# A change to a kernel

A Trainium2 kernel in raw Bass. Each change is traced through the code before it is run; then its result is given, and at the end why.

## The inputs

From the reference program:

~~~python
kernel_name = 'mk_recurrent_d2_jaxref_r8_12aa4e'
~~~

The reference program's inputs, by name, type and shape:

~~~text
L0_attn_x: float32 [1, 2048, 128]
L0_attn_Wq: float32 [128, 128]
L0_attn_bq: float32 [128]
L0_attn_Wk: float32 [128, 32]
L0_attn_bk: float32 [32]
L0_attn_Wv: float32 [128, 32]
L0_attn_bv: float32 [32]
L0_attn_ln_g: float32 [128]
L0_attn_ln_b: float32 [128]
L0_attn_Wo: float32 [128, 128]
L0_attn_bo: float32 [128]
L0_ffn_gate_W: float32 [128, 8]
L0_ffn_W1: float32 [8, 128, 64]
L0_ffn_b1: float32 [8, 64]
L0_ffn_W2: float32 [8, 64, 128]
L0_ffn_b2: float32 [8, 128]
L0_ffn_Ws1: float32 [128, 64]
L0_ffn_bs1: float32 [64]
L0_ffn_Ws2: float32 [64, 128]
L0_ffn_bs2: float32 [128]
L0_ffn_route_scale: float32 []
L1_attn_Wq: float32 [128, 128]
L1_attn_bq: float32 [128]
L1_attn_Wk: float32 [128, 128]
L1_attn_bk: float32 [128]
L1_attn_Wv: float32 [128, 128]
L1_attn_bv: float32 [128]
L1_attn_Wo: float32 [128, 128]
L1_attn_bo: float32 [128]
L1_ffn_router_w: float32 [64, 128]
L1_ffn_w_gate: float32 [64, 128, 96]
L1_ffn_w_up: float32 [64, 128, 96]
L1_ffn_w_down: float32 [64, 96, 128]
L1_ffn_ws_gate_up: float32 [128, 192]
L1_ffn_ws_down: float32 [96, 128]
~~~

## The kernel

This version passes the check below. Parts that the changes do not touch are left out, as marked.

~~~python
import numpy as np
import concourse.bass as bass
from concourse import mybir
from contextlib import ExitStack
FP32 = mybir.dt.float32
BF16 = mybir.dt.bfloat16
I32 = mybir.dt.int32
U32 = mybir.dt.uint32
ALU = mybir.AluOpType
ACT = mybir.ActivationFunctionType
AX = mybir.AxisListType
P = 128
T = 2048
D = 128
NT = T // P
CH = 512
NC = T // CH
TPC = CH // P
H = 16
HD = D // H
# ... lines 21 to 23 left out
VW = HD + 1
E0, F0 = 8, 64
E1, F1, TOPK, CAP = 64, 96, 8, 64
NJ = E1 // 2
JB = 4
ROUNDS = CAP // 8
EPT = P // 8
QPR = E1 // EPT
# ... lines 32 to 38 left out
YAT_TOP = 1.1
YAT_A = 2.1 * 2.1
YAT_B = 2 * 2.1 - YAT_TOP
IN_SHAPES = {
    "x": (T, D), "Wq0": (D, D), "bq0": (1, D), "Wk0": (D, KV0 * HD), "bk0": (1, KV0 * HD),
    "Wv0": (D, KV0 * HD), "bv0": (1, KV0 * HD), "ln_g": (D, 1), "ln_b": (D, 1), "Wo0": (D, D), "bo0": (1, D),
    "gate_W": (D, E0), "W1": (D, E0 * F0), "b1": (P, E0 // 2), "W2": (P, E0 // 2 * D), "b2": (E0, D),
    "Ws1": (D, F0), "bs1": (F0, 1), "Ws2": (F0, D), "bs2": (1, D), "route_scale": (1, 1),
    "Wq1": (D, D), "bq1": (1, D), "Wk1": (D, D), "bk1": (1, D), "Wv1": (D, D), "bv1": (1, D),
# ... lines 48 to 54 stand in the diff
            return ctx.enter_context(nc.sbuf_tensor(name, shape, dt))
        def sem(name):
            return ctx.enter_context(nc.semaphore(name))
        bank = [ctx.enter_context(nc.psum_tensor(f"bank{i}", [P, CH], FP32)) for i in range(4)]
# ... lines 59 to 61 left out
        XNT = sb("XNT", [P, T])
        QFT = sb("QFT", [P, H // 2, T], BF16)
        KFT = sb("KFT", [P, H // 2, T], BF16)
        Q32 = sb("Q32", [P, NT, D])
        K32 = sb("K32", [P, NT, D])
        VA = sb("VA", [P, NT, H * VW + 32 - VW])
        WORK = sb("WORK", [P, 2, HPG * 2 * CH])
        SG = sb("SG", [P, NT, D])
        AO = Q32
        ident = sb("ident", [P, P])
# ... lines 72 to 78 left out
        first_row = sb("first_row", [P, P])
        ones_col = sb("ones_col", [P, 1])
        iota = sb("iota", [P, T])
# ... lines 82 to 100 left out
        wsgu, wsd = sb("wsgu", [D, 2 * F1]), sb("wsd", [F1, D])
        wgu0 = sb("wgu0", [D, 2 * 2 * JB * F1])
        G32 = sb("G32", [P, H * VW])
        GC = sb("GC", [1, H * VW])
# ... lines 105 to 130 left out
        LROW = iota[:, 0:H * V2].rearrange("p (h n) -> p h n", h=H)
        LG, RP, MK, EX = (work[:, T + i * NT * E1:T + (i + 1) * NT * E1].rearrange("p (t e) -> p t e", t=NT) for i in range(4))
        MX8 = sb("MX8", [P, NT, 8])
        SC = work[0:E1, NJ * (D + E1):NJ * (D + E1) + T]
        IOD = work[0:E1, 0:T]
        TK = sb("TK", [E1, CAP])
        TOK = sb("TOK", [P, NJ])
        IDX = sb("IDX", [P, NJ], I32)
# ... lines 139 to 160 stand in the diff
            "x_in", "weights_in", "consts", "selectors", "dve_step", "pool_step", "out_stored",
            "moe_rows_out", "linear_out", "linear_in")
# ... lines 163 to 168 stand in the diff
                "var_ready", "std_ready", "xn_ready", "xnT_psum", "xnT_ready", "proj_psum", "even_evac", "odd_evac",
                "staged", "dup_staged", "featT_psum", "qfeat_evac", "kfeat_evac",
                "scores", "probs", "sums", "sums_evac", "sumsT", "ao_ready", "lnT_psum", "lnT_ready",
                "y_psum", "y_used", "x_done")}
            for i in range(2)]
        F = sems("gates_psum", "sig_ready", "gates_ready", "gateT_psum", "gateT_ready", "h_psum", "h_act",
# ... lines 175 to 188 stand in the diff
        NJB = NJ // JB
        WEIGHTS = [
            (wqkv0[:, 0:D], ins["Wq0"]), (wqkv0[:, D:D + 32], ins["Wk0"]), (wqkv0[:, D + 32:D + 64], ins["Wv0"]),
            (gate_w[:], ins["gate_W"]), (rscale[:], ins["route_scale"].to_broadcast([P, 1])),
            (w1[:], ins["W1"]), (b1[:], ins["b1"]), (w2[:].rearrange("p m d -> p (m d)"), ins["W2"]),
            (ws1[:], ins["Ws1"]), (bs1[:], ins["bs1"]), (ws2[:], ins["Ws2"]),
            (ln_g[:], ins["ln_g"]), (ln_b[:], ins["ln_b"]), (wo[0][:], ins["Wo0"]),
            (wqkv1[:, 0:D], ins["Wq1"]), (wqkv1[:, D:2 * D], ins["Wk1"]), (wqkv1[:, 2 * D:3 * D], ins["Wv1"]),
            (wo[1][:], ins["Wo1"]), (router[:], ins["router"]),
            (wsgu[:], ins["ws_gate_up"]), (wsd[:], ins["ws_down"]),
# ... lines 199 to 222 left out
                  ("logits", 3), ("values", 3))
        NPC = len(PIECES)
        def maxima_after(n, piece):
# ... lines 226 to 233 stand in the diff
        block = ctx.enter_context(nc.Block())
        @block.sync
        def _(sp):
            for c in range(NC):
                sp.dma_start(X[:, c * TPC:(c + 1) * TPC, :], x_rows[:, c * TPC:(c + 1) * TPC, :]).then_inc(x_in[c], 16)
            for dst, src in WEIGHTS:
                sp.dma_start(dst, src).then_inc(S["weights_in"], 16)
            sp.wait_ge(S["consts"], 1)
            for dst, src in BIASES:
                sp.dma_start(dst, src).then_inc(S["weights_in"], 16)
            sp.wait_ge(L[1]["xn_ready"], NC)
# ... lines 245 to 250 stand in the diff
                for h in range(2):
                    sp.dma_start(wgu[b % len(wgu)][:, 0, h], wg_v[:, h, b * JB:(b + 1) * JB, :]).then_inc(gu_in[b % len(wgu)], 16)
                    sp.dma_start(wgu[b % len(wgu)][:, 1, h], wu_v[:, h, b * JB:(b + 1) * JB, :]).then_inc(gu_in[b % len(wgu)], 16)
                if b >= len(wdn):
# ... lines 255 to 267 stand in the diff
                sp.dma_start(out_rows[:, c * TPC:(c + 1) * TPC, :], X[:, c * TPC:(c + 1) * TPC, :]).then_inc(S["out_stored"], 16)
            sp.wait_ge(S["out_stored"], 16 * NC)
        @block.gpsimd
        def _(pool):
            n_pool = [0]
            def step(ins_):
                n_pool[0] += 1
                ins_.then_inc(S["pool_step"], 1)
                pool.wait_ge(S["pool_step"], n_pool[0])
            for m in (bqkv0, b2, bs2, bo[0], bqkv1, bo[1], identb, first_row):
# ... lines 278 to 280 left out
            for m in (ident, identb):
                last = pool.affine_select(out=m[:], in_=m[:], compare_op=ALU.not_equal, fill=1.0, base=0,
                                          pattern=[[-1, P]], channel_multiplier=1)
# ... lines 284 to 289 left out
            pool.affine_select(out=gs, in_=gs, compare_op=ALU.not_equal, fill=1.0, base=0,
                               pattern=[[-1, E0], [0, F0]], channel_multiplier=1).then_inc(S["consts"], 1)
# ... lines 292 to 300 left out
            pool.affine_select(out=mask_qk[:], in_=mask_qk[:], compare_op=ALU.is_ge, fill=MASKED, base=0,
                               pattern=[[-1, P]], channel_multiplier=1)
            pool.affine_select(out=mask_kq[:], in_=mask_kq[:], compare_op=ALU.is_ge, fill=MASKED, base=0,
                               pattern=[[1, P]], channel_multiplier=-1).then_inc(S["consts"], 1)
            def gather_selectors():
                for q in range(QPR):
                    step(pool.affine_select(out=expert_row[:], in_=expert_row[:], compare_op=ALU.not_equal, fill=1.0, base=-EPT * q,
                                            pattern=[[-1, EPT], [0, 8]], channel_multiplier=1))
                pool.affine_select(out=expert_tile[:], in_=expert_tile[:], compare_op=ALU.is_ge, fill=0.0, base=0,
                                   pattern=[[-EPT, QPR]], channel_multiplier=1)
                step(pool.affine_select(out=row_expert[:], in_=row_expert[:], compare_op=ALU.is_ge, fill=0.0, base=0,
                                        pattern=[[-8, EPT]], channel_multiplier=1))
                pool.affine_select(out=expert_tile[:], in_=expert_tile[:], compare_op=ALU.is_ge, fill=0.0, base=EPT - 1,
# ... lines 314 to 319 stand in the diff
            def init_stage(l):
                if l == 1:
                    pool.wait_ge(R["xbT_psum"], NJB)
                    pool.wait_ge(R["ws_ready"], 1)
                qv = QF.rearrange("p b t (h n) -> p (b t h) n", n=64)
                kv = KF.rearrange("p b t (h n) -> p (b t h) n", n=64)
                for v in (qv, kv):
                    pool.memset(v[:, :, 0:8], 0.0)
                    step(pool.memset(v[:, :, 56:64], 0.0))
                nk = H if l else KV0
                if l == 0:
                    for b in range(2):
                        last = pool.memset(KF[:, b, :, 0:nk * 64].rearrange("p t (h n) -> p t h n", n=64)[:, :, :, 0:2], 1.0)
                else:
                    pool.memset(kv[:, :, 0:3], 1.0)
                    parts, rest = [], np.float32(YAT_TOP)
                    for _ in range(3):
                        bits = np.frombuffer(np.float32(rest).tobytes(), np.uint32)[0]
                        part = np.frombuffer(np.uint32(bits & 0xFFFF0000).tobytes(), np.float32)[0]
                        parts.append(float(part))
                        rest = np.float32(rest - part)
                    for i, v in enumerate(parts):
                        last = pool.memset(qv[:, :, i:i + 1], v)
                last.then_inc(L[l]["dup_staged"], 1)
# ... lines 344 to 355 left out
            init_stage(0)
            for c in range(NC):
                duplicates(0, c)
            pool.wait_ge(F["h_act"], H_STEPS)
            pool.iota(iota[:], pattern=[[1, T]], base=0, channel_multiplier=0,
# ... lines 361 to 366 stand in the diff
                for j in range(r * QPR, (r + 1) * QPR):
                    pool.indirect_dma_start(
# ... lines 369 to 385 stand in the diff
            def pair_matrices(h):
                if h >= 1:
                    pool.wait_ge(Y["matrices"], h)
                if h >= 2:
                    pool.wait_ge(Y["sums"], NC * MP * (h - 1))
                V3 = VA[:, :, h * VW:(h + 1) * VW].rearrange("p (m b) j -> p m b j", b=2)
                K3 = K32[:, :, h * HD:(h + 1) * HD].rearrange("p (m b) i -> p m b i", b=2)
                m_ = MM[:, h % 2].rearrange("p m (i j) -> p m i j", j=VW)
                t_ = MT.rearrange("p m (i j) -> p m i j", j=VW)
                for b, dst in ((0, m_), (1, t_)):
                    pool.tensor_tensor(dst[:, :, 0:HD, :], V3[:, :, b, :].unsqueeze(2).to_broadcast([P, MP, HD, VW]),
# ... lines 397 to 399 left out
                pool.tensor_tensor(MM[:, h % 2], MM[:, h % 2], MT, ALU.add).then_inc(Y["matrices"], 1)
            def combine(i):
                h, c = divmod(i, NC)
                pool.wait_ge(Y["sumsT_evac"], i + 1)
                t_ = TT[:, i % 2, :].rearrange("p (q i j) -> p q i j", q=TPC, j=VW)
                step(pool.tensor_tensor(TT[:, i % 2, :].rearrange("p (q n) -> p q n", n=V2), TT[:, i % 2, :].rearrange("p (q n) -> p q n", n=V2),
                                        LROW[:, h, :].unsqueeze(1).to_broadcast([P, TPC, V2]), ALU.add))
                step(pool.tensor_tensor(t_[:, :, 0:HD], t_[:, :, 0:HD],
                                        Q32[:, c * TPC:(c + 1) * TPC, h * HD:(h + 1) * HD].unsqueeze(3).to_broadcast([P, TPC, HD, VW]),
                                        ALU.mult))
                step(pool.tensor_tensor(t_[:, :, 0:4], t_[:, :, 0:4], t_[:, :, 4:8], ALU.add))
                step(pool.tensor_tensor(t_[:, :, 0:2], t_[:, :, 0:2], t_[:, :, 2:4], ALU.add))
                step(pool.tensor_tensor(t_[:, :, 0], t_[:, :, 0], t_[:, :, 1], ALU.add))
# ... lines 413 to 422 stand in the diff
        def _(act):
            def norm(l):
                act.wait_ge(L[l]["var_ready"], 1)
                act.activation(nrm[:, 1, 0:NT], nrm[:, 0, 0:NT], ACT.Sqrt).then_inc(L[l]["std_ready"], 1)
                for c in range(NC):
                    act.wait_ge(L[l]["xnT_psum"], c + 1)
                    act.copy(XNT[:, c * CH:(c + 1) * CH], bank[c % 2][:]).then_inc(L[l]["xnT_ready"], 1)
# ... lines 430 to 437 left out
            def evacuate_features(l, c):
                for t in range(c * TPC, (c + 1) * TPC):
                    act.wait_ge(L[l]["featT_psum"], t + 1)
                    src = pair_bank[t % 2][:, 0, :].bitcast(BF16).rearrange("p (a n) -> p a n", n=P)
                    act.copy(QFT[:, :, t * P:(t + 1) * P], src).then_inc(L[l]["qfeat_evac"], 1)
            def duplicates(c):
# ... lines 444 to 446 left out
                act.copy(q[:, :, 32:40], q[:, :, 8:16]).then_inc(N1["dup_queries"], 1)
# ... lines 448 to 454 left out
            for c in range(NC):
                act.wait_ge(F["gateT_psum"], c + 1)
                act.copy(gateT[0:E0, c * CH:(c + 1) * CH], bank[c % 2][0:E0, :]).then_inc(F["gateT_ready"], 1)
            def ffn_out(c):
                i = down_step(c)
                act.wait_ge(F["h_psum"], i + 1)
                act.copy(SG[:, c * TPC:(c + 1) * TPC, :], bank[i % 2][:].rearrange("p (t n) -> p t n", n=D)).then_inc(F["h_act"], 1)
# ... lines 462 to 472 left out
            def m_rows(n):
# ... lines 474 to 476 left out
                act.copy(QFT[0:2, 2 * g:2 * g + 2, c * CH:(c + 1) * CH], src[0:2]).then_inc(M["m_rows_a"], 1)
# ... lines 478 to 491 left out
            def end_layer(l):
                for c in range(NC):
# ... lines 494 to 497 left out
                    else:
                        act.copy(XNT[:, c * CH:(c + 1) * CH], bank[c % 2][:]).then_inc(L[l]["lnT_ready"], 1)
            act.wait_ge(L[0]["ao_ready"], len(STEPS))
            act.activation(SG[:], SG[:], ACT.Silu).then_inc(F["ffn_silu"], 1)
# ... lines 502 to 505 left out
            for b in range(2):
                act.wait_ge(R["logits_psum"], b + 1)
                act.copy(LG[:, 8 * b:8 * b + 8, :], bank[b][:].rearrange("p (t e) -> p t e", e=E1)).then_inc(R["logits_evac"], 1)
# ... lines 509 to 513 left out
            def shared_silu(c):
                act.wait_ge(R["sh_psum"], c + 1)
                if c >= 2:
                    act.wait_ge(R["sh_ready"], c - 1)
                act.activation(HH[:, c % 2, :], pair_bank[c % 2][0:F1, 0, :], ACT.Silu).then_inc(R["sh_silu"], 1)
# ... lines 519 to 521 left out
            for b in range(NJB):
                act.wait_ge(R["xbT_psum"], b + 1)
                act.copy(XBT[:, b * JB:(b + 1) * JB, :].rearrange("p j n -> p (j n)"), bank[2 + b % 2][:]).then_inc(R["xbT_ready"], 1)
            shared_silu(2)
            shared_silu(3)
            act.wait_ge(N1["qk_sq"], 1)
            act.activation(nrm[:, 1, :], nrm[:, 0, :], ACT.Sqrt).then_inc(N1["qk_norm"], 1)
            for b in range(NJB):
                act.wait_ge(R["gu_psum"], b + 1)
                if b < 2:
                    act.wait_ge(R["sh_ready"], NC)
                else:
                    act.wait_ge(R["h_ready"], b - 1)
# ... lines 535 to 544 stand in the diff
                    duplicates(c + 2)
            act.preload_act_table_set("natural_log_exp_and_others")
            def evacuate_pair_sums(i):
                act.wait_ge(Y["sums"], MP * (i + 1))
                if i >= 2:
                    act.wait_ge(Y["sumsT"], i - 1)
                act.copy(TS[:, i % 2, :], bank[i % 2][0:V2, :]).then_inc(Y["sums_evac"], 1)
            def evacuate_transposed(i):
# ... lines 553 to 555 left out
                act.copy(TT[:, i % 2, :], bank[2 + i % 2][:, 0:TPC * V2]).then_inc(Y["sumsT_evac"], 1)
            NB = NU // UB
            BPI = MP // UB
            for b in range(NB + 3):
# ... lines 560 to 565 left out
                done = b - 2
                if done >= 0 and done % BPI == BPI - 1:
                    evacuate_pair_sums(done // BPI)
                done = b - 4
# ... lines 570 to 575 stand in the diff
            n_dve = [0]
            def step(ins_):
                n_dve[0] += 1
                ins_.then_inc(S["dve_step"], 1)
                dve.wait_ge(S["dve_step"], n_dve[0])
            def inverse_std(l, ready_sem, ready_value, first):
# ... lines 582 to 584 left out
            def refine(n, add):
# ... lines 586 to 599 left out
            def layernorm(l, src, dst, var_sem, std_wait, done_sem):
                step(dve.tensor_scalar(nrm[:, 0, 0:NT], mv[:, :, 1], LN_EPS, None, ALU.add))
                dve.sem_inc(var_sem, 1)
# ... lines 603 to 617 left out
            def split_features(l, nk, c):
                ts = slice(c * TPC, (c + 1) * TPC)
# ... lines 620 to 637 left out
            def evacuate_kfeatures(l, nk, c):
                for t in range(c * TPC, (c + 1) * TPC):
                    dve.wait_ge(L[l]["featT_psum"], t + 1)
                    src = pair_bank[t % 2][:, 1, :].bitcast(BF16)[:, 0:nk * 64].rearrange("p (a n) -> p a n", n=P)
                    if l == 0:
                        dve.tensor_copy(KFT[0:64, 0:nk:2, t * P:(t + 1) * P], src[0:64])
                        dve.tensor_copy(KFT[64:128, 1:nk:2, t * P:(t + 1) * P], src[64:128]).then_inc(L[l]["kfeat_evac"], 1)
                    else:
                        dve.tensor_copy(KFT[:, 0:nk // 2, t * P:(t + 1) * P], src).then_inc(L[l]["kfeat_evac"], 1)
# ... lines 647 to 666 left out
            dve.tensor_tensor(gatew[:], small[:, :, 16:24],
                              nrm[:, 1, 0:NT].unsqueeze(2).to_broadcast([P, NT, E0]), ALU.mult).then_inc(F["gates_ready"], 1)
            for c in range(NC):
                for m in range(NM - 1):
# ... lines 671 to 673 left out
                    dve.tensor_tensor(HT(c, m), HT(c, m), bank[2 + i % 2][:], ALU.mult).then_inc(F["h_gated"], 1)
# ... lines 675 to 686 left out
            def minus_max(n):
# ... lines 688 to 697 left out
                dve.tensor_tensor(hi[:, :, :, 1], m3, hi[:, :, :, 0], ALU.subtract).then_inc(M["minus_max"], 1)
                dve.wait_ge(M["mT_psum"], n + 1)
                src = bank[3][:, :].bitcast(BF16).rearrange("p (a n) -> p a n", n=CH)
                dve.tensor_copy(QFT[64:66, 2 * g:2 * g + 2, c * CH:(c + 1) * CH], src[64:66]).then_inc(M["m_rows_b"], 1)
# ... lines 702 to 706 left out
            def normalize(l, n):
# ... lines 708 to 717 left out
                dve.tensor_tensor(dst, src[:, :, :, 0:HD], den.unsqueeze(3).to_broadcast([P, TPC, HPG, HD]),
                                  ALU.mult).then_inc(L[l]["ao_ready"], 1)
# ... lines 720 to 734 left out
            def add_branches(l, stride):
                for t in range(NT):
                    dve.wait_ge(L[l]["y_psum"], t + 1)
                    dve.tensor_tensor(AO[:, t, :], bank[2 + t % 2][:, 0:D], SG[:, t, :], ALU.mult).then_inc(L[l]["y_used"], 1)
# ... lines 739 to 754 left out
            def squares():
                dve.wait_ge(L[1]["even_evac"], NT)
                for i, src in enumerate(flat):
                    for c in range(NC):
                        at = i * n1 + c * TPC * H
                        step(dve.tensor_tensor(SQ, src[:, c * CH:(c + 1) * CH], src[:, c * CH:(c + 1) * CH], ALU.mult))
                        step(dve.tensor_reduce(nrm[:, 0, at:at + TPC * H], SQ.rearrange("p (a n) -> p a n", n=HD), axis=AX.X, op=ALU.add))
                dve.sem_inc(N1["qk_sq"], 1)
            def scale_queries_keys():
                for i, (src, sign) in enumerate(zip(flat, (1.0, -1.0))):
                    s3 = src.rearrange("p (a n) -> p a n", n=HD)
# ... lines 766 to 771 stand in the diff
            step(last)
            for t in range(NT):
                last = dve.match_replace(RP[:, t, :], MX8[:, t, :], LG[:, t, :], -3e38)
            step(last)
            dve.tensor_tensor(EX, LG, MX8[:, :, 0:1].to_broadcast([P, NT, E1]), ALU.subtract).then_inc(R["shifted"], 1)
            step(dve.tensor_tensor(MK, LG, RP, ALU.not_equal))
            dve.wait_ge(R["exp_ready"], 1)
            step(dve.tensor_tensor(EX, EX, MK, ALU.mult))
            step(dve.tensor_reduce(nrm[:, 0, 0:NT], EX, axis=AX.X, op=ALU.add))
            step(dve.reciprocal(nrm[:, 1, 0:NT], nrm[:, 0, 0:NT]))
            dve.tensor_tensor(EX, EX, nrm[:, 1, 0:NT].unsqueeze(2).to_broadcast([P, NT, E1]), ALU.mult).then_inc(R["route_ready"], 1)
# ... lines 783 to 789 left out
            def round_indices(r):
                dve.wait_ge(R["slotT_psum"], r + 1)
                cols = slice(r * QPR, (r + 1) * QPR)
                step(dve.tensor_scalar(TOK[:, cols], bank[r % 2][:, 0:QPR], -1.0, float(T), ALU.mult, ALU.add))
                dve.tensor_scalar(IDX[:, cols], TOK[:, cols], float(T - 1), None, ALU.min).then_inc(R["idx_ready"], 1)
            for r in range(ROUNDS):
                step(dve.max(TK[:, 8 * r:8 * r + 8], SC))
                dve.tensor_tensor(AR[:, r % 2], TK[:, 8 * r:8 * r + 8].unsqueeze(1).to_broadcast([E1, EPT, 8]), expert_row[:],
                                  ALU.mult).then_inc(R["slots_ready"], 1)
                if r < ROUNDS - 1:
                    step(dve.match_replace(SC, TK[:, 8 * r:8 * r + 8], SC, 0.0))
                if r >= 1:
                    round_indices(r - 1)
            round_indices(ROUNDS - 1)
            for c in range(NC):
                if c == 2:
                    squares()
# ... lines 807 to 814 stand in the diff
                last = dve.tensor_tensor(WSEL[:, :, q], GX[:, q:NJ:QPR, D + q * EPT:D + (q + 1) * EPT],
                                         row_expert[:].unsqueeze(1).to_broadcast([P, ROUNDS, EPT]), ALU.mult)
            last.then_inc(R["wsel_ready"], 1)
            dve.wait_ge(R["wT_psum"], 1)
            dve.tensor_copy(WT[:], bank[1][0:E1, 0:CAP]).then_inc(R["wT_ready"], 1)
            dve.wait_ge(R["ws_psum"], 1)
            step(dve.tensor_copy(WS[:], bank[1][:, CAP:CAP + NJ]))
            dve.sem_inc(R["ws_ready"], 1)
            for b in range(NJB):
                dve.wait_ge(R["silu_ready"], b + 1)
                if b >= 2:
                    dve.wait_ge(R["y_psum"], b - 1)
# ... lines 827 to 833 stand in the diff
                    dve.wait_ge(N1["qk_norm"], 1)
# ... lines 835 to 853 stand in the diff
                    split_features(1, H, c + 2)
            for u in range(NU):
                dve.wait_ge(Y["distances"], u + 1)
# ... lines 857 to 860 left out
                dve.tensor_tensor(PW[:, (u // UB) % NPW, u % UB, :], pair_bank[u % 2][:, 0, :], UCOPY[:, u % 2, :],
                                  ALU.mult).then_inc(Y["product"], 1)
            dve.wait_ge(Y["combined"], NU // MP)
            step(dve.tensor_scalar(DEN, DEN, 1e-6, None, ALU.add))
# ... lines 865 to 870 stand in the diff
            def transpose_tiles(src, c, dst):
                for i in range(TPC):
                    last = pe.transpose(dst[:, i * P:(i + 1) * P], src[:, c * TPC + i, :], ident[:])
# ... lines 874 to 880 left out
            def project(l, w, b, n):
                pe.wait_ge(L[l]["xnT_ready"], NC)
                for t in range(NT):
# ... lines 884 to 889 left out
                    pe.matmul(o[:, 0:n], first_row[:], b[:], start=False, stop=True).then_inc(L[l]["proj_psum"], 1)
            def features(l, nk, chunk):
                for t in range(chunk * TPC, (chunk + 1) * TPC):
                    pe.wait_ge(L[l]["dup_staged"], t // TPC + 2)
                    if l == 1:
                        pe.wait_ge(N1["dup_queries"], t // TPC + 1)
# ... lines 896 to 1060 left out
            def end_layer(l, w, b):
# ... lines 1062 to 1069 left out
                for t in range(NT):
# ... lines 1071 to 1075 left out
                    pe.matmul(o, first_row[:], b[:], start=False, stop=True).then_inc(L[l]["y_psum"], 1)
# ... lines 1077 to 1085 left out
            pe.wait_ge(R["route_ready"], 1)
# ... lines 1087 to 1092 left out
            def shared(c):
                if c < 2:
                    pe.wait_ge(L[1]["even_evac"], NT)
                else:
                    pe.wait_ge(R["sh_ready"], c - 1)
# ... lines 1098 to 1100 left out
                last.then_inc(R["sh_psum"], 1)
# ... lines 1102 to 1104 left out
            for r in range(ROUNDS + 2):
                if r < ROUNDS:
                    pe.wait_ge(S["selectors"], 1)
                    pe.wait_ge(R["slots_ready"], r + 1)
                    if r >= 2:
                        pe.wait_ge(R["idx_ready"], r - 1)
                    pe.matmul(bank[r % 2][:, 0:QPR], AR[:, r % 2].rearrange("p a s -> p (a s)"), expert_tile[:],
                              start=True, stop=True).then_inc(R["slotT_psum"], 1)
                b = r - 2
                if b >= 0:
                    pe.wait_ge(gathered[b], 16 * QPR)
                    if b >= 2:
                        pe.wait_ge(R["xbT_ready"], b - 1)
# ... lines 1118 to 1129 stand in the diff
            last.then_inc(R["wT_psum"], 1)
            pe.wait_ge(R["wT_ready"], 1)
# ... lines 1132 to 1143 stand in the diff
            def gate_up(b):
                pe.wait_ge(R["xbT_ready"], NJB)
                pe.wait_ge(gu_in[b % len(wgu)], 64 * (b // len(wgu) + 1))
                if b >= 2:
                    pe.wait_ge(R["h_ready"], b - 1)
                for which in range(2):
                    for i in range(JB):
                        for half in range(2):
                            last = pe.matmul(pair_bank[b % 2][0:F1, which, i * P + half * CAP:i * P + (half + 1) * CAP],
                                             wgu[b % len(wgu)][:, which, half, i, :],
                                             expert_rows(half * NJ + b * JB + i), start=True, stop=True)
                last.then_inc(R["gu_psum"], 1)
            def expert_down(b):
                pe.wait_ge(R["h_ready"], b + 1)
                pe.wait_ge(dn_in[b % len(wdn)], 32 * (b // len(wdn) + 1))
                if b >= 2:
                    pe.wait_ge(R["y_weighted"], b - 1)
                for i in range(JB):
                    for half in range(2):
                        last = pe.matmul(bank[2 + b % 2][64 * half:64 * half + 64, i * D:(i + 1) * D],
                                         HH[:, 2 + b % 2, i * P + half * CAP:i * P + (half + 1) * CAP],
                                         wdn[b % len(wdn)][:, half, i, :], start=True, stop=True)
                last.then_inc(R["y_psum"], 1)
            pe.wait_ge(R["sh_ready"], NC)
            gate_up(0)
            for b in range(NJB):
# ... lines 1170 to 1189 stand in the diff
            pe.wait_ge(L[1]["kfeat_evac"], NT)
            def distances(u):
                i, m = divmod(u, MP)
                h, c = divmod(i, NC)
# ... lines 1194 to 1196 left out
                for b in range(2):
                    blk = 2 * m + b
                    last = pe.matmul(pair_bank[u % 2][:, b, :], KFT[r:r + 64, h // 2, blk * P:(blk + 1) * P],
                                     QFT[r:r + 64, h // 2, c * CH:(c + 1) * CH], start=True, stop=True)
# ... lines 1201 to 1230 left out
def kernel(**inputs):
# ... lines 1232 to 1236 left out
    laid = {
# ... lines 1238 to 1252 left out
        "w_up": a["L1_ffn_w_up"].transpose(1, 0, 2).reshape(D, E1 * F1),
        "w_down": a["L1_ffn_w_down"].transpose(1, 0, 2).reshape(F1, E1 * D),
# ... lines 1255 to 1257 left out
    arrays, ins = {}, {}
    for name, shape in IN_SHAPES.items():
        arrays[f"in_{name}"] = np.ascontiguousarray(laid[name])
        assert arrays[f"in_{name}"].shape == shape, name
        ins[name] = nc.dram_tensor(f"in_{name}", shape, FP32, kind="ExternalInput").ap()
# ... lines 1263 to 1268 stand in the diff
~~~

## The check

Each version is built for the chip and then run in the instruction-level simulator with its race detector on. The run must end, and the outputs must be finite and agree with the reference within bounds. A version can fail by a data race, a semaphore race, a deadlock, NaN or inf, wrong values, a read of memory that it has not written, or a refusal by the build. The simulator fills memory that was never written with NaN and refuses most reads of bytes that still belong to an earlier tile.

## Change 1, to the kernel above

~~~diff
--- before.py
+++ after.py
@@ -48,7 +48,7 @@
     "Wo1": (D, D), "bo1": (1, D), "router": (D, E1), "w_gate": (D, E1 * F1), "w_up": (D, E1 * F1),
     "w_down": (F1, E1 * D), "ws_gate_up": (D, 2 * F1), "ws_down": (F1, D),
 }
-def two_layers(nc, ins, out, scratch, lin):
+def two_layers(nc, ins, out, scratch, lin, slot_out):
     ctx = ExitStack()
     with ctx:
         def sb(name, shape, dt=FP32):
@@ -139,22 +139,30 @@
         WS = sb("WS", [P, NJ])
         WT = sb("WT", [E1, CAP])
         AR = sb("AR", [E1, 2, EPT, 8])
+        upto = sb("upto", [P, P], BF16)
+        all_ones = sb("all_ones", [P, P], BF16)
+        expert_base = sb("expert_base", [P, E1])
+        slot_rows = sb("slot_rows", [P, NT, TOPK], I32)
+        early_qft = QFT[:, :, :].rearrange("p a b -> p (a b)").bitcast(FP32)
+        CODE = early_qft[:, 0:NT * E1].rearrange("p (t e) -> p t e", e=E1)
+        VALID = early_qft[:, NT * E1:2 * NT * E1].rearrange("p (t e) -> p t e", e=E1)
+        MKB = early_qft[:, 2 * NT * E1:2 * NT * E1 + NT * E1 // 2].bitcast(BF16).rearrange("p (t e) -> p t e", e=E1)
+        GPD = TOPK // 2
+        GY = wgu0[:].rearrange("p (b k n) -> p b k n", b=3, k=GPD)
         WSEL = work[:, NJ * (D + E1):NJ * (D + E1) + ROUNDS * E1].rearrange("p (r q a) -> p r q a", r=ROUNDS, q=QPR)
         YW = XNT[:, 2 * CH:4 * CH].rearrange("p (b j n) -> p b j n", b=2, j=JB)
         SQ = work[:, NJ * (D + E1) + T // 2:NJ * (D + E1) + T // 2 + CH]
         GX = work[:, 0:NJ * (D + E1)].rearrange("p (j n) -> p j n", j=NJ)
         XBT = KFT[:, :, :].rearrange("p a b -> p (a b)").bitcast(FP32)[:, 0:NJ * P].rearrange("p (j n) -> p j n", j=NJ)
-        YS = QFT[:, :, :].rearrange("p a b -> p (a b)")[:, 0:NJ * 3 * D].rearrange("p (k j n) -> p k j n", k=3, j=NJ)
         HH = XN[:].rearrange("p t n -> p (t n)")[0:F1, :].rearrange("p (b n) -> p b n", b=4)
         SHH = SG[:].rearrange("p t n -> p (t n)")[0:F1, :]
-        later_oh = KFT[:, :, :].rearrange("p a b -> p (a b)").bitcast(FP32)[:, NJ * P:2 * NJ * P]
-        later_qft = QFT[:, :, :].rearrange("p a b -> p (a b)").bitcast(FP32)[:, NJ * 3 * D // 2:]
+        later_kft = KFT[:, :, :].rearrange("p a b -> p (a b)").bitcast(FP32)[:, NJ * P:2 * NJ * P]
+        later_qft = QFT[:, :, :].rearrange("p a b -> p (a b)").bitcast(FP32)[:, H // 4 * T - 2 * 2 * JB * D:]
         NGU, NDN = 2 * 2 * JB * F1, 2 * JB * D
         wgu = [m.rearrange("p (w h j f) -> p w h j f", w=2, h=2, j=JB) for m in (
-            wgu0[:], later_oh[:, 0:NGU], later_oh[:, NGU:2 * NGU])]
+            wgu0[:], later_kft[:, 0:NGU], later_kft[:, NGU:2 * NGU])]
         wdn = [m[0:F1].rearrange("p (h j n) -> p h j n", h=2, j=JB) for m in (
-            later_qft[:, 0:NDN], later_qft[:, NDN:2 * NDN], later_oh[:, 2 * NGU:2 * NGU + NDN])]
-        OH = KFT[:, :, :].rearrange("p a b -> p (a b)")[:, NJ * P * 2:NJ * P * 4].rearrange("p (b j n) -> p b j n", b=2, j=NJ)
+            later_qft[:, 0:NDN], later_qft[:, NDN:2 * NDN], later_kft[:, 2 * NGU:2 * NGU + NDN])]
         def sems(*names):
             return {n: sem(n) for n in names}
         S = sems(
@@ -163,6 +171,7 @@
         x_in = [sem(f"x_in{c}") for c in range(NC)]
         gu_in = [sem(f"gate_up_in{c}") for c in range(3)]
         dn_in = [sem(f"down_in{c}") for c in range(3)]
+        outputs_in = [sem(f"outputs_in{c}") for c in range(3)]
         gathered = [sem(f"gathered{c}") for c in range(ROUNDS)]
         L = [
             {n: sem(f"l{i}_{n}") for n in (
@@ -175,14 +184,15 @@
                  "gsel_psum", "h_gated", "ffn_silu")
         M = sems("max_scores", "max_done", "minus_max", "mT_psum", "m_rows_a", "m_rows_b")
         R = sems("logits_psum", "logits_evac", "shifted", "exp_ready", "route_ready", "maskT_psum", "score_ready",
-                 "slots_ready", "slotT_psum", "idx_ready", "tok_psum", "wsel_ready", "wT_psum", "wT_ready", "ws_psum", "ws_ready", "xbT_psum", "xbT_ready", "gu_psum", "silu_ready",
-                 "h_ready", "y_psum", "y_weighted", "y_split", "onehot", "sh_psum", "sh_silu", "sh_ready", "z_psum", "z_silu")
+                 "slots_ready", "slotT_psum", "idx_ready", "wsel_ready", "wT_psum", "wT_ready", "ws_psum", "ws_ready", "xbT_psum", "xbT_ready", "gu_psum", "silu_ready",
+                 "h_ready", "y_psum", "y_weighted", "y_stored", "mask_copied", "rank_psum", "rows_ready", "shared_psum", "shared_evac", "gathered", "z_added", "sh_psum", "sh_silu", "sh_ready", "z_silu")
         N1 = sems("dup_queries", "qk_sq", "qk_norm", "qk_scaled", "g_psum", "g_ready")
         Y = sems("distances", "copied", "product", "logs", "inverse", "sums", "sums_evac", "sumsT", "sumsT_evac",
                  "matrices", "combined")
         x_rows = ins["x"].rearrange("(t p) d -> p t d", p=P)
         out_rows = out.rearrange("(t p) d -> p t d", p=P)
         scratch_rows = scratch.rearrange("(t p) n -> p t n", p=P)
+        slot_out_rows = slot_out[1:1 + E1 * CAP, :].rearrange("(e s) d -> s e d", s=CAP)
         wg_v = ins["w_gate"].rearrange("d (h j f) -> d h j f", h=2, j=NJ)
         wu_v = ins["w_up"].rearrange("d (h j f) -> d h j f", h=2, j=NJ)
         wd_v = ins["w_down"].rearrange("f (h j d) -> f h j d", h=2, j=NJ)
@@ -226,8 +236,7 @@
             total, pieces = len(MAXIMA[n + 1]), NPC * (len(UNITS[0](STEPS[n][0])) - 1) + 2
             return min(total, (piece + 1) * total // pieces)
         SPLIT_AFTER = (3, 5)
-        REFINE_AFTER, SCALE_AFTER = 0, 1
-        LINEAR_AFTER = 2
+        REFINE_AFTER, SCALE_AFTER, RANKS_AFTER, SHARED_AFTER, LINEAR_AFTER = 0, 1, 1, (4, 5), 6
         hidden_step = lambda c, m: NM * c + m + max(0, c - 1)
         down_step = lambda c: NM * min(c + 2, NC) + c
         H_STEPS = down_step(NC - 1) + 1
@@ -245,6 +254,12 @@
             sp.dma_start(scratch_rows[:, :, 0:D], XN[:, :, :]).then_inc(S["moe_rows_out"], 16)
             sp.wait_ge(R["route_ready"], 1)
             sp.dma_start(scratch_rows[:, :, D:D + E1], EX).then_inc(S["moe_rows_out"], 16)
+            sp.dma_start(slot_out[0:1, :], first_row[1:2, :]).then_inc(R["y_stored"], 16)
+            def store_outputs(b):
+                sp.wait_ge(R["y_weighted"], b + 1)
+                for h in range(2):
+                    sp.dma_start(slot_out_rows[:, h * NJ + b * JB:h * NJ + (b + 1) * JB, :],
+                                 YW[h * CAP:(h + 1) * CAP, b % 2]).then_inc(R["y_stored"], 16)
             for b in range(NJB):
                 if b >= len(wgu):
                     sp.wait_ge(R["gu_psum"], b - len(wgu) + 1)
@@ -255,13 +270,16 @@
                     sp.wait_ge(R["y_psum"], b - len(wdn) + 1)
                 for h in range(2):
                     sp.dma_start(wdn[b % len(wdn)][:, h], wd_v[:, h, b * JB:(b + 1) * JB, :]).then_inc(dn_in[b % len(wdn)], 16)
+                if b >= len(wdn):
+                    store_outputs(b - len(wdn))
+            for b in range(NJB - len(wdn), NJB):
+                store_outputs(b)
             sp.wait_ge(N1["g_ready"], 1)
             for h in range(H):
                 sp.dma_start(lin[h:h + 1, 0:HD * VW].rearrange("a (i j) -> (a i) j", j=VW),
                              G32[h * HD:(h + 1) * HD, h * VW:(h + 1) * VW]).then_inc(S["linear_out"], 16)
             sp.dma_start(lin[:, HD * VW:V2].rearrange("h (a j) -> a h j", a=1), GC[:].rearrange("p (h j) -> p h j", j=VW)).then_inc(S["linear_out"], 16)
             sp.wait_ge(S["linear_out"], 16 * (H + 1))
-            sp.wait_ge(R["onehot"], NT)
             sp.dma_start(LROW, lin.rearrange("(a h) n -> a h n", a=1).to_broadcast([P, H, V2])).then_inc(S["linear_in"], 16)
             for c in range(NC):
                 sp.wait_ge(L[1]["x_done"], c + 1)
@@ -314,6 +332,11 @@
                                    pattern=[[EPT, QPR]], channel_multiplier=-1)
                 pool.affine_select(out=row_expert[:], in_=row_expert[:], compare_op=ALU.is_ge, fill=0.0, base=7,
                                    pattern=[[8, EPT]], channel_multiplier=-1)
+                pool.iota(expert_base[:], pattern=[[CAP, E1]], base=0, channel_multiplier=0, allow_small_or_imprecise_dtypes=True)
+                step(pool.memset(upto[:], 1.0))
+                pool.affine_select(out=upto[:], in_=upto[:], compare_op=ALU.is_ge, fill=0.0, base=0,
+                                   pattern=[[1, P]], channel_multiplier=-1)
+                pool.memset(all_ones[:], 1.0)
                 for a in range(EPT):
                     step(pool.affine_select(out=row_slot[:], in_=row_slot[:], compare_op=ALU.not_equal, fill=1.0, base=-8 * a,
                                             pattern=[[-1, 8]], channel_multiplier=1))
@@ -361,6 +384,9 @@
                       allow_small_or_imprecise_dtypes=True)
             gather_selectors()
             pool.sem_inc(S["selectors"], 1)
+            pool.wait_ge(R["route_ready"], 1)
+            step(pool.tensor_copy(MKB, MK))
+            pool.sem_inc(R["mask_copied"], 1)
             pool.wait_ge(S["moe_rows_out"], 32)
             for r in range(ROUNDS):
                 pool.wait_ge(R["idx_ready"], r + 1)
@@ -369,17 +395,7 @@
                         out=GX[:, j, :], out_offset=None, in_=scratch[:, :],
                         in_offset=bass.IndirectOffsetOnAxis(ap=IDX[:, j:j + 1].bitcast(U32), axis=0),
                     ).then_inc(gathered[r], 16)
-            def split_outputs(b):
-                pool.wait_ge(R["y_weighted"], b + 1)
-                y, jb = YW[:, b % 2], slice(b * JB, (b + 1) * JB)
-                step(pool.tensor_copy(YS[:, 0, jb, :], y))
-                step(pool.tensor_tensor(y, y, YS[:, 0, jb, :], ALU.subtract))
-                step(pool.tensor_copy(YS[:, 1, jb, :], y))
-                pool.tensor_tensor(YS[:, 2, jb, :], y, YS[:, 1, jb, :], ALU.subtract).then_inc(R["y_split"], 1)
-            for b in range(NJB):
-                split_outputs(b)
-                if b == 0:
-                    init_stage(1)
+            init_stage(1)
             for c in range(NC):
                 duplicates(1, c)
             pool.wait_ge(S["linear_in"], 16)
@@ -413,10 +429,32 @@
                 ts = slice(c * TPC, (c + 1) * TPC)
                 pool.tensor_tensor(NUM[:, ts, h, :], t_[:, :, 0, 0:HD], t_[:, :, HD, 0:HD], ALU.add)
                 pool.tensor_tensor(DEN[:, ts, h], t_[:, :, 0, HD], t_[:, :, HD, HD], ALU.add).then_inc(Y["combined"], 1)
+            def gather_outputs(i):
+                t, half = divmod(i, 2)
+                for k in range(GPD):
+                    pool.indirect_dma_start(
+                        out=GY[:, i % 3, k, :], out_offset=None, in_=slot_out[:, :],
+                        in_offset=bass.IndirectOffsetOnAxis(ap=slot_rows[:, t, half * GPD + k:half * GPD + k + 1].bitcast(U32), axis=0),
+                    ).then_inc(outputs_in[i % 3], 16)
+            def add_outputs(i):
+                t = i // 2
+                pool.wait_ge(outputs_in[i % 3], 16 * GPD * (i // 3 + 1))
+                step(pool.tensor_tensor(GY[:, i % 3, 0:2], GY[:, i % 3, 0:2], GY[:, i % 3, 2:4], ALU.add))
+                step(pool.tensor_tensor(GY[:, i % 3, 0], GY[:, i % 3, 0], GY[:, i % 3, 1], ALU.add))
+                step(pool.tensor_tensor(SG[:, t, :], SG[:, t, :], GY[:, i % 3, 0], ALU.add))
             pair_matrices(0)
             pair_matrices(1)
+            pool.wait_ge(R["rows_ready"], 1)
+            pool.wait_ge(R["y_stored"], 16 * (1 + 2 * NJB))
+            pool.wait_ge(R["shared_evac"], NC)
             for i in range(H * NC):
                 combine(i)
+                if i < 2 * NT:
+                    gather_outputs(i)
+                if 2 <= i < 2 * NT + 2:
+                    add_outputs(i - 2)
+                if i == 2 * NT + 1:
+                    pool.sem_inc(R["z_added"], 1)
                 if i % NC == NC - 1 and i // NC + 2 < H:
                     pair_matrices(i // NC + 2)
         @block.scalar
@@ -535,10 +573,11 @@
                 act.activation(HH[:, b % 2, :], pair_bank[b % 2][0:F1, 0, :], ACT.Silu).then_inc(R["silu_ready"], 1)
                 if b == SPLIT_AFTER[0] + 2:
                     duplicates(0)
+                if b in SHARED_AFTER:
+                    for c in range(2 * SHARED_AFTER.index(b), 2 * SHARED_AFTER.index(b) + 2):
+                        act.wait_ge(R["shared_psum"], c + 1)
+                        act.copy(SG[:, c * TPC:(c + 1) * TPC, :], bank[c % 2][:].rearrange("p (t n) -> p t n", n=D)).then_inc(R["shared_evac"], 1)
             duplicates(1)
-            for t in range(NT):
-                act.wait_ge(R["z_psum"], t + 1)
-                act.activation(SG[:, t, :], bank[t % 2][:, 0:D], ACT.Silu).then_inc(R["z_silu"], 1)
             for c in range(NC):
                 evacuate_features(1, c)
                 if c + 2 < NC:
@@ -570,6 +609,8 @@
                 if done >= 0 and done % BPI == BPI - 1:
                     evacuate_transposed(done // BPI)
             evacuate_transposed(NU // MP - 1)
+            act.wait_ge(R["z_added"], 1)
+            act.activation(SG[:], SG[:], ACT.Silu).then_inc(R["z_silu"], 1)
             end_layer(1)
         @block.vector
         def _(dve):
@@ -766,6 +807,18 @@
                     dve.scalar_tensor_tensor(s3, s3, sign, nrm[:, 3, i * n1:(i + 1) * n1].unsqueeze(2).to_broadcast([P, n1, HD]),
                                              ALU.mult, ALU.mult).then_inc(N1["qk_scaled"], 1)
                 dve.wait_ge(N1["qk_scaled"], 2)
+            def find_slot_rows():
+                for half in range(2):
+                    ts = slice(half * NT // 2, (half + 1) * NT // 2)
+                    rank = bank[half][:].rearrange("p (t e) -> p t e", e=E1)
+                    dve.wait_ge(R["rank_psum"], half + 1)
+                    dve.scalar_tensor_tensor(VALID[:, ts], rank, CAP + 0.5, MKB[:, ts], ALU.is_le, ALU.mult)
+                    step(dve.tensor_tensor(CODE[:, ts], rank, expert_base[:].unsqueeze(1).to_broadcast([P, NT // 2, E1]), ALU.add))
+                    step(dve.tensor_tensor(CODE[:, ts], CODE[:, ts], VALID[:, ts], ALU.mult))
+                for t in range(NT):
+                    last = dve.max(MX8[:, t, :], CODE[:, t, :])
+                step(last)
+                dve.tensor_copy(slot_rows[:], MX8[:]).then_inc(R["rows_ready"], 1)
             dve.wait_ge(R["logits_evac"], 2)
             for t in range(NT):
                 last = dve.max(MX8[:, t, :], LG[:, t, :])
@@ -807,8 +860,6 @@
                 dve.wait_ge(R["sh_silu"], c + 1)
                 dve.tensor_tensor(SHH[:, c * CH:(c + 1) * CH], pair_bank[c % 2][0:F1, 1, :],
                                   HH[:, c % 2, :], ALU.mult).then_inc(R["sh_ready"], 1)
-            dve.wait_ge(R["tok_psum"], 1)
-            dve.tensor_scalar(TOK[:], bank[0][:, 0:NJ], -1.0, float(T), ALU.mult, ALU.add)
             for r in range(ROUNDS):
                 dve.wait_ge(gathered[r], 16 * QPR)
             for q in range(QPR):
@@ -827,7 +878,7 @@
                 dve.tensor_tensor(HH[:, 2 + b % 2, :], pair_bank[b % 2][0:F1, 1, :], HH[:, b % 2, :], ALU.mult).then_inc(R["h_ready"], 1)
                 dve.wait_ge(R["y_psum"], b + 1)
                 if b >= 2:
-                    dve.wait_ge(R["y_split"], b - 1)
+                    dve.wait_ge(R["y_stored"], 16 * (1 + 2 * (b - 1)))
                 dve.tensor_tensor(YW[:, b % 2], bank[2 + b % 2][:].rearrange("p (j n) -> p j n", n=D),
                                   WS[:, b * JB:(b + 1) * JB].unsqueeze(2).to_broadcast([P, JB, D]), ALU.mult).then_inc(R["y_weighted"], 1)
                 if b == REFINE_AFTER:
@@ -835,19 +886,13 @@
                     refine(2 * n1, 1e-8)
                 if b == SCALE_AFTER:
                     scale_queries_keys()
+                if b == RANKS_AFTER + 1:
+                    find_slot_rows()
                 if b in SPLIT_AFTER:
                     split_features(1, H, SPLIT_AFTER.index(b))
-            for t in range(NT):
-                if t >= 2:
-                    dve.wait_ge(R["z_psum"], t - 1)
-                dve.tensor_tensor(OH[:, t % 2], TOK[:].unsqueeze(2).to_broadcast([P, NJ, P]),
-                                   iota[:, t * P:(t + 1) * P].unsqueeze(1).to_broadcast([P, NJ, P]),
-                                   ALU.is_equal).then_inc(R["onehot"], 1)
-                if t == LINEAR_AFTER + 2:
-                    dve.wait_ge(N1["g_psum"], 1)
-                    dve.tensor_copy(G32[:], bank[2][:, 0:H * VW])
-                    dve.tensor_scalar(GC[:], bank[3][0:1, 0:H * VW], -YAT_B, None, ALU.mult).then_inc(N1["g_ready"], 1)
-            dve.wait_ge(R["z_psum"], NT)
+            dve.wait_ge(N1["g_psum"], 1)
+            dve.tensor_copy(G32[:], bank[0][:, 0:H * VW])
+            dve.tensor_scalar(GC[:], bank[1][0:1, 0:H * VW], -YAT_B, None, ALU.mult).then_inc(N1["g_ready"], 1)
             for c in range(NC):
                 evacuate_kfeatures(1, H, c)
                 if c + 2 < NC:
@@ -865,6 +910,7 @@
             step(dve.reciprocal(DEN, DEN))
             dve.tensor_tensor(AO[:].rearrange("p t (h n) -> p t h n", n=HD), NUM,
                               DEN.unsqueeze(3).to_broadcast([P, NT, H, HD]), ALU.mult).then_inc(L[1]["ao_ready"], 1)
+            dve.wait_ge(R["z_silu"], 1)
             add_branches(1, 0)
         @block.tensor
         def _(pe):
@@ -1118,12 +1164,9 @@
                     for i in range(JB):
                         last = pe.transpose(bank[2 + b % 2][:, i * P:(i + 1) * P], GX[:, b * JB + i, 0:D], ident[:])
                     last.then_inc(R["xbT_psum"], 1)
-            pe.wait_ge(R["idx_ready"], ROUNDS)
-            for half in range(2):
-                last = pe.matmul(bank[0][64 * half:64 * half + 64, 0:NJ], TK[:], ident[0:E1, half * NJ:(half + 1) * NJ], start=True, stop=True)
-            last.then_inc(R["tok_psum"], 1)
             shared(2)
             shared(3)
+            pe.wait_ge(R["idx_ready"], ROUNDS)
             pe.wait_ge(R["wsel_ready"], 1)
             for r in range(ROUNDS):
                 last = pe.matmul(bank[1][0:E1, 8 * r:8 * r + 8], WSEL[:, r].rearrange("p q a -> p (q a)"), row_slot[:], start=True, stop=True)
@@ -1132,12 +1175,32 @@
             for half in range(2):
                 last = pe.matmul(bank[1][64 * half:64 * half + 64, CAP:CAP + NJ], WT[:], ident[0:E1, half * NJ:(half + 1) * NJ], start=True, stop=True)
             last.then_inc(R["ws_psum"], 1)
+            def ranks():
+                pe.wait_ge(R["ws_ready"], 1)
+                pe.wait_ge(R["mask_copied"], 1)
+                for half in range(2):
+                    first, end = half * NT // 2, (half + 1) * NT // 2
+                    pe.matmul(bank[half][:], upto[:], MKB[:, first:end].rearrange("p t e -> p (t e)"), start=True, stop=False)
+                    for t in range(end - 1):
+                        at = max(t + 1, first)
+                        last = pe.matmul(bank[half][:, (at - first) * E1:], all_ones[:],
+                                         MKB[:, t:t + 1].to_broadcast([P, end - at, E1]), start=False, stop=t == end - 2)
+                    last.then_inc(R["rank_psum"], 1)
+            def shared_out(c):
+                pe.wait_ge(R["rows_ready"], 1)
+                if c >= 2:
+                    pe.wait_ge(R["shared_evac"], c - 1)
+                for i in range(TPC):
+                    t = c * TPC + i
+                    last = pe.matmul(bank[c % 2][:, i * D:(i + 1) * D], SHH[:, t * P:(t + 1) * P], wsd[:], start=True, stop=True)
+                last.then_inc(R["shared_psum"], 1)
             def linear_part():
                 pe.wait_ge(N1["qk_scaled"], 2)
+                pe.wait_ge(R["shared_evac"], NC)
                 for t in range(NT):
-                    pe.matmul(bank[2][:, 0:H * VW], K32[:, t, :], VA[:, t, 0:H * VW], start=t == 0, stop=t == NT - 1)
+                    pe.matmul(bank[0][:, 0:H * VW], K32[:, t, :], VA[:, t, 0:H * VW], start=t == 0, stop=t == NT - 1)
                 for t in range(NT):
-                    last = pe.matmul(bank[3][0:1, 0:H * VW], ones_col[:], VA[:, t, 0:H * VW], start=t == 0, stop=t == NT - 1)
+                    last = pe.matmul(bank[1][0:1, 0:H * VW], ones_col[:], VA[:, t, 0:H * VW], start=t == 0, stop=t == NT - 1)
                 last.then_inc(N1["g_psum"], 1)
             xbt5 = XBT.rearrange("p (r q) (a s) -> p r q a s", r=ROUNDS, a=EPT)
             expert_rows = lambda e: xbt5[:, :, e // EPT, e % EPT, :]
@@ -1170,20 +1233,13 @@
                 if b + 1 < NJB:
                     gate_up(b + 1)
                 expert_down(b)
-            pe.wait_ge(R["y_split"], NJB)
-            for t in range(NT):
-                pe.wait_ge(R["onehot"], t + 1)
-                if t >= 2:
-                    pe.wait_ge(R["z_silu"], t - 1)
-                o = bank[t % 2][:, 0:D]
-                pe.matmul(o, SHH[:, t * P:(t + 1) * P], wsd[:], start=True, stop=False)
-                for j in range(NJ):
-                    for part in range(3):
-                        last = pe.matmul(o, OH[:, t % 2, j, :], YS[:, part, j, :], start=False, stop=j == NJ - 1 and part == 2)
-                last.then_inc(R["z_psum"], 1)
-                if t == LINEAR_AFTER:
+                if b == RANKS_AFTER:
+                    ranks()
+                if b in SHARED_AFTER:
+                    shared_out(2 * SHARED_AFTER.index(b))
+                    shared_out(2 * SHARED_AFTER.index(b) + 1)
+                if b == LINEAR_AFTER:
                     linear_part()
-            pe.wait_ge(R["z_silu"], NT)
             for c in range(NC):
                 features(1, H, c)
             pe.wait_ge(L[1]["qfeat_evac"], NT)
@@ -1263,6 +1319,7 @@
     out = nc.dram_tensor("out", (T, D), FP32, kind="ExternalOutput").ap()
     scratch = nc.dram_tensor("token_rows", (T, D + E1), FP32, kind="Internal").ap()
     lin = nc.dram_tensor("linear_part", (H, V2), FP32, kind="Internal").ap()
-    two_layers(nc, ins, out, scratch, lin)
+    slot_out = nc.dram_tensor("slot_outputs", (1 + E1 * CAP, D), FP32, kind="Internal").ap()
+    two_layers(nc, ins, out, scratch, lin, slot_out)
     r = run_bass_kernel_spmd(nc, [arrays], core_ids=[0])
     return r.results[0]["out"].reshape(1, T, D)
~~~

### Trace

1. The diff in order.
   - `slot_out`, DRAM [4097,128], is a new argument.
   - New tiles: `upto`, `all_ones` (bf16), `expert_base`, `slot_rows` (I32).
   - CODE, VALID and MKB become views of QFT. GY becomes a view of wgu0. YS and OH are dropped; `wdn` moves within QFT.
   - Semaphores: three `outputs_in`, plus y_stored, mask_copied, rank_psum, rows_ready, shared_psum, shared_evac, gathered (in `R`), z_added. tok_psum, y_split, onehot and z_psum go.
   - Sync: a zero-row DMA and `store_outputs`, all on y_stored; the onehot wait goes.
   - Pool: selector constants, MKB copy, earlier `init_stage(1)`, gathers and adds among the combines.
   - ACT: shared evacuation into SG, and a late Silu.
   - DVE: `find_slot_rows`; the YW wait moves to y_stored; G32/GC now come from banks 0 and 1.
   - PE: `ranks`, `shared_out`, `linear_part` on banks 0 and 1; the one-hot loop goes.

2. View sizes. QFT holds 8·2048 bf16 = 8192 fp32 per partition. CODE takes 0:1024, VALID 1024:2048, MKB 2048:2560. `later_qft` starts at 8192−2048 = 6144, and two NDN of 1024 end at 8192, so nothing overlaps. GY needs 3·4·128 = 1536, and wgu0 has 2·2·4·96 = 1536. New SBUF is 256+256+256+512 = 1280 bytes; the total cannot be formed from the printed lines.

3. Are the ranks right? `upto` keeps 1 where m−k ≥ 0, so the first matmul counts rows k ≤ m, inclusive. Half 0: t=0 adds tile 0 to columns 64:512 (7·64 = 448), and t=6 adds tile 6 to 448:512 with stop. Half 1: t=0..7 add to the whole bank, and t=14 adds to 448:512. The start=True matmul covers all 512 columns of the bank, so every column's bit is set before the additions; the Trainium skill's PSUM page says later writes then accumulate. bf16 zeros and ones with fp32 sums are exact.

4. Does the code name the right row? CODE = 64e + rank, from 1 to 4096, and `slot_out[1:...]` puts expert e, slot s at 1+64e+s, so rank = s+1 matches. TOK = T − score makes the descending maxima run in ascending token order. Ranks above 64 give VALID 0 and hence row 0, which holds `first_row[1:2, :]`. The fill of first_row stands in left-out lines; its use as a bias selector fits a zero row 1. `dve.max` yields eight distinct codes or zeros. Index 4096 lies inside 4097 rows.

5. Writers before readers for the new constants. `iota(expert_base)` precedes a stepped memset, `upto` is stepped before its select, and the select and `all_ones` precede the stepped row_slot loop. `sem_inc(S["selectors"])` follows, and PE waits for selectors before `ranks`. DVE reads expert_base only after rank_psum. MKB: Pool waits route_ready, steps the copy, then increments mask_copied, which PE awaits. MK lies at work 4096:5120, inside GX's 0:6144, but the gathers come after that step.

6. Are banks 0 and 1 free for `ranks`? Earlier users are slotT, read before idx_ready reaches 8, and wT/ws, read before ws_ready. PE waits for both. `shared_out(0)` waits rows_ready, after DVE's last rank read. `shared_out(2)` waits shared_evac 1, and `linear_part` waits shared_evac 4. Each reuse has its wait.

7. SG aliases SHH. `shared_out(c)` reads SHH columns of tiles 4c..4c+3, and ACT overwrites those same columns only after shared_psum c+1, so no later chunk's input is destroyed. Pool adds to SG after shared_evac 4, Silu waits z_added, and `add_branches(1, 0)` waits z_silu.

8. Can Pool's gathers clash? At trip i, gather i fills slot i%3; add i−3 finished, stepped, at trip i−1. The wait is 64·(i//3+1) on a semaphore with only that slot's four DMAs outstanding. i=0: 64; i=16 (slot 1): 384; i=31 (slot 1): 704. wgu0's last reader is gate_up(6), done before y_stored reaches 272.

9. Is there a cycle? PE at b=1 runs `ranks`, DVE uses it after b=2, and PE first needs rows_ready at b=4. ACT at b=4 waits shared_psum after issuing silu 5, which is what expert_down(4) needs. Pool's `init_stage(1)` now needs only xbT_psum and ws_ready. Every wait has a producer not behind it.

10. Is y_stored counted safely? Its issuers are the zero row (+16) and two DMAs per block (+32). DVE's wait is `dve.wait_ge(R["y_stored"], 16 * (1 + 2 * (b - 1)))`: b=2 waits 48, b=3 waits 80, b=7 waits 208. As sums these name the right block: 48 = zero row + block 0, guarding YW slot 0.

11. Must those 48 come from block 0? Sync issues store 0 in trip b=3. In trip b=4 it waits gu_psum 2 and y_psum 2, then in `store_outputs(1)` waits y_weighted 2 and issues two more DMAs on y_stored. DVE raises y_weighted to 2 at b=1, before its b=2 wait. Nothing in Sync's trips 3 to 4 waits on y_stored. While DVE stands at 48, up to 16+32+32 = 80 increments may be in flight.

12. Does Sync's single queue order them? The Trainium skill's DMA page says completion is not FIFO per issuing engine, and that two DMAs in flight sharing a semaphore can let a threshold pass before the earlier one has landed. So early engine increments of block 1's stores can meet the 48 while part of block 0's store is still reading `YW[:, 0]`. DVE would then overwrite `YW[:, 0]` for b=2.

13. Does a later wait repeat it? At b=3 DVE waits 80. Store 2 needs y_weighted 3, which DVE gives at b=2, before that wait, so block 2's increments can help meet 80. The pattern holds up to b=7. By contrast `gu_in`, `dn_in`, `gathered`, `x_in` and `outputs_in` have one semaphore per slot or chunk. Pool's final 16·(1+16) = 272 is the full total and is unambiguous.

14. One remaining place. `pair_matrices(0)` and `(1)` run before Pool's y_stored wait. Whether MM or MT share XNT with YW stands in left-out lines, so no verdict rests there.

15. Weighing. Ranks, codes, bank reuse and gather slots hold up. The fault is the intermediate waits on y_stored: DVE's wait for 48 can be satisfied by store 1 instead of store 0. The unordered overwrite of YW is its consequence, and the ambiguous wait itself is met first. The forecast is a semaphore race reported on y_stored; the remaining doubt is whether the detector treats one queue's DMAs as ordered.

Verdict before the run: it fails with a semaphore race (chance of passing: 24 in 100).

### Result

The version failed with a semaphore race.

~~~text
SemaphoreRace: DVE (I-6385) waits for semaphore $217 y_stored >= 48, which can be met by SP (I-92) (incremented it to 16), SP (I-120) (incremented it to 32), SP (I-121) (incremented it to 48) and also by SP (I-121) (incremented it to 48), SP (I-131) (incremented it to 64), SP (I-132) (incremented it to 80): on hardware the wait may pass after either.
~~~

## Trying a fix

Steps 10 to 13 found this. The DVE wait is the one for b=2. SP I-92 is the zero row, I-120 and I-121 store block 0, and I-131 and I-132 store block 1. The repair must keep block b+1's increments behind block b's full count; a wait in `store_outputs` needs no new semaphore.

~~~diff
--- before.py
+++ after.py
@@ -261,4 +261,5 @@
                     sp.dma_start(slot_out_rows[:, h * NJ + b * JB:h * NJ + (b + 1) * JB, :],
                                  YW[h * CAP:(h + 1) * CAP, b % 2]).then_inc(R["y_stored"], 16)
+                sp.wait_ge(R["y_stored"], 16 * (1 + 2 * (b + 1)))
             for b in range(NJB):
                 if b >= len(wgu):
~~~

Sync now waits 48, 80, up to 272, each the exact sum issued so far, so later increments follow those that DVE counts. The waits depend only on Sync's own issued DMAs, so they close no cycle. The last one also puts `linear_in` behind all stores, which covers step 14 for Pool. What remains is a memory race or a wrong value in left-out aliases that the first stop hid. Chance of passing: 77 in 100.

The patched version passed the check.

The pass confirms that the wait in `store_outputs` closes the race; the patched version was not run on a chip. It cures the fault but adds more order than needed: Sync holds the next stores and later weight loads until the block's stores land, giving up their overlap. "The repair must keep" is too strong: a semaphore per `YW` slot would also do.

## Why change 1 failed

The deciding rule is the Trainium skill's DMA page: completion is not FIFO per issuing engine, so when DMAs in flight together share a semaphore, a wait for part of their total can pass before the DMA that it is meant for has landed. Before the change these lines were safe: DVE waited for `y_split`, which the compute instructions of Pool raised once per block, in order. A chip could be harmed, by that page: DVE could overwrite `YW[:, 0]` while block 0's store still reads it, leaving wrong `slot_out` rows (not run).

The trace in hindsight. The forecast was right, and steps 11 and 12 decided it. Step 1's statement that `wdn` moves within QFT is false: the old start `NJ * 3 * D // 2` and the new start `H // 4 * T - 2 * 2 * JB * D` are both 6144, so only the expression changes; the verdict does not rest on it. Recounting gives 48, 80, 208 and 272 for `y_stored`, 64, 384 and 704 for `outputs_in`, and 1280 new bytes, as written.

Step 4 rested partly on left-out lines, the fill of `first_row` and the making of the scores. Step 14 left `MM`/`MT` against `YW` open. In the patched version the last wait, for 272, puts `linear_in`, and so Pool's pair matrices, behind all the stores. It keeps the ranks, codes, bank reuse and gather slots of steps 3 to 8, and passes the check. The failing run also settles step 15's doubt for these stores: the detector does not treat their increments of `y_stored` as ordered, although one queue issues them.

To carry over. When a change makes a compute engine wait on a DMA semaphore before reusing a buffer slot, compare the threshold with everything that may be in flight on that semaphore. If DMAs other than those it is meant to count can supply part of the count, the wait does not name the DMA it is meant for.
